# A change to a kernel

A Trainium2 kernel in raw Bass. Each change is traced through the code before it is run; then its result is given, and at the end why.

## The inputs

The reference program's inputs, by name, type and shape:

~~~text
x: float32 [2, 1024, 256]
ctx_1024: float32 [2, 77, 256]
L0_attn_Wq: float32 [256, 256]
L0_attn_bq: float32 [256]
L0_attn_Wk: float32 [256, 256]
L0_attn_bk: float32 [256]
L0_attn_Wv: float32 [256, 256]
L0_attn_bv: float32 [256]
L0_attn_Wo: float32 [256, 256]
L0_attn_bo: float32 [256]
L0_xattn_wq: float32 [256, 256]
L0_xattn_bq: float32 [256]
L0_xattn_wk: float32 [256, 256]
L0_xattn_bk: float32 [256]
L0_xattn_wv: float32 [256, 256]
L0_xattn_bv: float32 [256]
L0_xattn_wo: float32 [256, 256]
L0_xattn_bo: float32 [256]
L0_ffn_wg: float32 [256, 8]
L0_ffn_w1: float32 [8, 256, 1024]
L0_ffn_b1: float32 [8, 1024]
L0_ffn_w2: float32 [8, 1024, 256]
L0_ffn_b2: float32 [8, 256]
L1_attn_Wq: float32 [256, 256]
L1_attn_Wk: float32 [256, 256]
L1_attn_Wv: float32 [256, 256]
L1_attn_Wo: float32 [256, 256]
L1_xattn_Wq: float32 [256, 256]
L1_xattn_bq: float32 [256]
L1_xattn_Wk: float32 [256, 256]
L1_xattn_bk: float32 [256]
L1_xattn_Wv: float32 [256, 256]
L1_xattn_bv: float32 [256]
L1_xattn_Wh: float32 [256, 256]
L1_xattn_bh: float32 [256]
L1_ffn_q_node_w: float32 [15, 256]
L1_ffn_q_node_b: float32 [15]
L1_ffn_q_w1: float32 [16, 256, 64]
L1_ffn_q_b1: float32 [16, 64]
L1_ffn_q_w2: float32 [16, 64, 256]
L1_ffn_q_b2: float32 [16, 256]
L1_ffn_k_node_w: float32 [15, 256]
L1_ffn_k_node_b: float32 [15]
L1_ffn_k_w1: float32 [16, 256, 64]
L1_ffn_k_b1: float32 [16, 64]
L1_ffn_k_w2: float32 [16, 64, 256]
L1_ffn_k_b2: float32 [16, 256]
L1_ffn_v_node_w: float32 [15, 256]
L1_ffn_v_node_b: float32 [15]
L1_ffn_v_w1: float32 [16, 256, 64]
L1_ffn_v_b1: float32 [16, 64]
L1_ffn_v_w2: float32 [16, 64, 256]
L1_ffn_v_b2: float32 [16, 256]
~~~

## The kernel

This version passes the check below. Parts that the changes do not touch are left out, as marked.

~~~python
from contextlib import ExitStack
import concourse.bass as bass
from concourse import mybir
F32 = mybir.dt.float32
BF16 = mybir.dt.bfloat16
U32 = mybir.dt.uint32
ALU = mybir.AluOpType
ACT = mybir.ActivationFunctionType
AX = mybir.AxisListType
P = 128
B, S, D = 2, 1024, 256
N = B * S
NT = N // P
KD = D // P
H, DH = 16, 16
G = H // 4
L = 77
CH = 512
NCH = N // CH
EPS = 1e-5
E_, C_, F_ = 8, N // 8, 1024
NLEAF, LEAFW, NNODE = 16, 64, 15
VW = DH + 1
VROW = H * VW + 15
STACK = 96
# ... lines 26 to 32 left out
PARTS = 4
class Stage:
    def __init__(self, name, keys, ternary=False, rope=False, quant=False, bias=True, mixed=False, index=0):
        self.name, self.keys, self.ternary, self.rope = name, keys, ternary, rope
        self.quant, self.bias, self.index = quant, bias, index
# ... lines 38 to 43 left out
        self.early, self.fill = (6, 3) if self.cross else (8, 3)
        self.kch = 1 if self.cross else keys // CH
        items, late = [], []
        for gi in range(B * G):
# ... lines 48 to 61 left out
        for n, it in enumerate(items):
# ... lines 63 to 66 left out
        for it in items:
# ... lines 68 to 73 left out
SELF0 = Stage("self0", S, ternary=True, quant=True, index=0)
CROSS0 = Stage("cross0", L, index=1)
SELF1 = Stage("self1", S, rope=True, bias=False, index=3)
CROSS1 = Stage("cross1", L, mixed=True, index=4)
ATTN = (SELF0, CROSS0, SELF1, CROSS1)
def units(a):
    out = [("k", 0, hh, 0, B * L) for hh in range(KD)] if a.cross else []
    for b in range(B):
        for hh in range(KD):
            for which in "q" if a.cross else "qk":
                out += [(which, b, hh, b * S + c, CH) for c in range(0, S, CH)]
    return out
def pool_marks(a):
    return 4 if a.index < 2 else 8
def weight_loads(a):
    return 4 + 4 * a.bias + a.cross
# ... lines 90 to 96 stand in the diff
        "tern_sum": 2 * a.ternary, "tern_tot": 2 * a.ternary, "wready": 1 * a.ternary,
        "ymax": 1 * a.quant, "ygmax": 1 * a.quant,
    }
    for i in range(PARTS):
        c[f"st{i}"] = 16 * len(range(i, nu, PARTS))
# ... lines 102 to 108 left out
def decoder_kernel(nc, d, out, upto=UPTO):
    ctx = ExitStack()
    with ctx:
        def sb(name, shape, dt=F32):
            return ctx.enter_context(nc.sbuf_tensor(name, shape, dt))
        def sem(name):
            return ctx.enter_context(nc.semaphore(name))
        x = sb("x", [P, NT, D])
        norm = sb("norm", [P, 2 * NT * D])
        xn = norm[:, 0:NT * D].rearrange("p (t n) -> p t n", t=NT)
        xn_t = norm[:, NT * D:].rearrange("p (k n) -> p k n", k=KD)
# ... lines 120 to 127 left out
        ve = sb("ve", [P, NT])
        sd = sb("sd", [P, NT])
        rstd = sb("rstd", [P, NT])
        tmp_r = sb("tmp_r", [P, NT])
        y_max = sb("y_max", [P, 4])
# ... lines 133 to 138 stand in the diff
        def cut(words, dt=F32):
            a = arena[:, top[0]:top[0] + words]
            top[0] += words
            assert top[0] <= AW, top[0]
            return a if dt == F32 else a.bitcast(dt)
# ... lines 144 to 162 left out
        proj = [cut(CH) for _ in range(2)]
        rest = [cut(CH) for _ in range(2)]
        roped = [cut(CH) for _ in range(2)]
        parts = [cut(3 * CH // 2, BF16).rearrange("p (s n) -> p s n", s=3) for _ in range(PARTS)]
        mx_raw = cut(2 * 32).rearrange("p (k n) -> p k n", k=2)
        mx = cut(2 * 32).rearrange("p (k n) -> p k n", k=2)
# ... lines 169 to 171 left out
        ctxn = [cut(D) for _ in range(2)]
        ctxn_t = [cut(D).rearrange("p (k n) -> p k n", k=KD) for _ in range(2)]
        ahead = top[0]
        cos_t = cut(S)
        sin_t = cut(S)
# ... lines 177 to 179 left out
        y_all = cut(NT * D).rearrange("p (t n) -> p t n", t=NT)
# ... lines 181 to 188 left out
        tern_a = cut(4)
        tern_c = cut(4)
# ... lines 191 to 197 stand in the diff
        onehot = cut(NT * E_).rearrange("p (t e) -> p t e", t=NT)
        before = (NT - 1) * E_
        onehot_pad = cut((before + NT * E_) // 2, BF16)
# ... lines 201 to 207 left out
        g_val = cut(NT)
# ... lines 209 to 213 left out
        w1e = [cut(KD * F_).rearrange("p (k n) -> p k n", k=KD) for _ in range(2)]
        w2e = [cut((F_ // P) * D).rearrange("p (k n) -> p k n", n=D) for _ in range(2)]
        disp = [cut(2 * D).rearrange("p (s n) -> p s n", s=2) for _ in range(2)]
        disp_t = [cut(KD * C_).rearrange("p (k n) -> p k n", k=KD) for _ in range(2)]
        hid = [cut((F_ // P) * C_).rearrange("p (k n) -> p k n", n=C_) for _ in range(2)]
        eo = [cut(2 * D).rearrange("p (s n) -> p s n", s=2) for _ in range(2)]
        back = cut(NT * D).rearrange("p (t n) -> p t n", t=NT)
        zero = back
        assert top[0] <= ahead
        top[0] = ahead
        w1e.insert(0, cut(KD * F_).rearrange("p (k n) -> p k n", k=KD))
        w2e.insert(0, cut((F_ // P) * D).rearrange("p (k n) -> p k n", n=D))
        go = cut(NT * 48).rearrange("p (t n) -> p t n", t=NT)
# ... lines 227 to 234 stand in the diff
        leaf_b = [cut(F_ // 2, BF16) for _ in range(3)]
        fb1 = cut(3 * (F_ // P)).rearrange("p (i n) -> p i n", i=3)
# ... lines 237 to 251 left out
        ps = ctx.enter_context(nc.psum_tensor("ps", [P, 8, CH], F32))
# ... lines 253 to 258 left out
        disp_d = dram("disp_d", [N, D])
# ... lines 260 to 263 left out
        s_rotary = sem("s_rotary")
# ... lines 265 to 267 left out
        s_pool0 = sem("s_pool0")
# ... lines 269 to 272 left out
        def vlink(v, ins):
            nv[0] += 1
            ins.then_inc(ev, 1)
            v.wait_ge(ev, nv[0])
        def alink(a, ins):
            na[0] += 1
            ins.then_inc(ea, 1)
            a.wait_ge(ea, na[0])
        def per_stage(*names):
            return {n: [sem(f"{n}{i}") for i in range(6)] for n in names}
        s_ln = per_stage("ln_var", "ln_sd", "ln_xn", "ln_tp", "ln_ev")
# ... lines 284 to 292 stand in the diff
        for a, qp, kp in zip(ATTN, q_parts, k_parts):
            AT[a.index] = (a, s, dict(base), qp, kp)
# ... lines 295 to 300 left out
        def scalar_done(eng, n):
            if n in AT:
                eng.wait_ge(s["cev"], AT[n][2]["cev"] + NT)
            elif n == 2:
                eng.wait_ge(m["hev"], E_ * F_ // P)
        block = ctx.enter_context(nc.Block())
        @block.tensor
        def _(pe):
            def layer_norm(n):
                for u in range(NT // 2):
                    pe.wait_ge(s_ln["ln_xn"][n], 2 * u + 2)
                    if u >= 2:
                        pe.wait_ge(s_ln["ln_ev"][n], u - 1)
                    for k in range(KD):
                        for t in range(2):
# ... lines 316 to 321 stand in the diff
                    pe.wait_ge(s["tern_sum"], o["tern_sum"] + 1)
# ... lines 323 to 327 left out
                pe.wait_ge(s_w[a.index], 16 * weight_loads(a))
                pe.wait_ge(s_ln["ln_ev"][a.index], NT // 2)
                done = [0]
                def max_items(upto_):
                    while done[0] < min(upto_, len(a.items)):
# ... lines 333 to 344 left out
                        else:
# ... lines 346 to 351 left out
                            if a.cross:
                                for j in range(4):
                                    mm = pe.matmul(ps[:, bank, j * L:(j + 1) * L],
                                                   q_ring[slot][0:STACK, j, qt * P:(qt + 1) * P],
                                                   keys(a, gi, j, 0, L)[0:STACK], start=True, stop=True)
                            else:
                                mm = pe.matmul(ps[:, bank, :], q_ring[slot][0:STACK, j, qt * P:(qt + 1) * P],
                                               keys(a, gi, j, kc * CH, CH)[0:STACK],
                                               start=True, stop=True)
                        mm.then_inc(s["mi"], 1)
                        done[0] += 1
                for u, (which, b, hh, c, w) in enumerate(units(a)):
                    if u >= 2:
                        pe.wait_ge(s["pj_act"], o["pj_act"] + u - 1)
                    src = xn_t if which == "q" else (ctx_t if a.cross else xn_t)
                    for k in range(KD):
                        mm = pe.matmul(ps[:, u % 2, 0:w], wts[which][:, k, hh * P:(hh + 1) * P],
                                       src[:, k, c:c + w], start=(k == 0), stop=(k == KD - 1))
# ... lines 370 to 376 stand in the diff
                nv_t = B if a.cross else NT
                for t in range(nv_t):
                    if t >= 2:
                        pe.wait_ge(s["vev"], o["vev"] + t - 1)
                    elif t == 0:
                        pe.wait_ge(s["pj_act"], o["pj_act"] + len(units(a)))
                    for k in range(KD):
                        lhs = ctx_t[:, k, t * L:(t + 1) * L] if a.cross else xn_t[:, k, t * P:(t + 1) * P]
                        mm = pe.matmul(ps[0:a.krows, t % 2, 0:D], lhs, wts["v"][:, k, :],
                                       start=(k == 0), stop=(k == KD - 1))
                    mm.then_inc(s["vpj"], 1)
# ... lines 388 to 399 left out
                        pe.wait_ge(s["oev"], o["oev"] + n // a.ktiles)
# ... lines 401 to 452 left out
                def project(t):
# ... lines 454 to 458 left out
                    for k in range(KD):
                        mm = pe.matmul(ps[:, 6 + t % 2, 0:D], ctxn_t[t % 2][:, k, :], wts["o"][:, k, :],
# ... lines 461 to 470 left out
            def rotate(a, s, o, u):
                pe.wait_ge(s["pj_act"], o["pj_act"] + u + 1)
                if u >= 2:
                    pe.wait_ge(s["pj_roped"], o["pj_roped"] + u - 1)
                w = units(a)[u][4]
                pe.matmul(ps[:, 2 + u % 2, 0:w], rot[:, :], proj[u % 2][:, 0:w], start=True, stop=True)\
                  .then_inc(s["pj_rot"], 1)
# ... lines 478 to 489 stand in the diff
                                   onehot_pad[:, before - k * E_:before - k * E_ + NT * E_],
                                   start=(k == 0), stop=(k == NT - 1))
                mm.then_inc(m["cum"], 1)
                def turn(e):
# ... lines 494 to 496 left out
                    for k in range(KD):
                        for c in range(2):
                            mm = pe.transpose(ps[:, 0, k * C_ + c * P:k * C_ + (c + 1) * P],
                                              disp[e % 2][:, c, k * P:(k + 1) * P], ident[:, :])
                    mm.then_inc(m["tp"], 1)
                turn(0)
                for e in range(E_):
                    pe.wait_ge(m["dt"], e + 1)
                    pe.wait_ge(m[f"w1_{e % 3}"], 32 * (e // 3 + 1))
                    for ht in range(F_ // P):
# ... lines 507 to 509 left out
                        for k in range(KD):
                            mm = pe.matmul(ps[:, 1 + u % 3, 0:C_], w1e[e % 3][:, k, ht * P:(ht + 1) * P],
                                           disp_t[e % 2][:, k, :], start=(k == 0), stop=(k == KD - 1))
                        mm.then_inc(m["h"], 1)
                    if e + 1 < E_:
                        turn(e + 1)
                    pe.wait_ge(m["hev"], (e + 1) * (F_ // P))
                    for c in range(2):
                        v = 2 * e + c
                        if v >= 2:
                            pe.wait_ge(m["yev"], v - 1)
                        for ht in range(F_ // P):
                            mm = pe.matmul(ps[:, 6 + v % 2, 0:D], hid[e % 2][:, ht, c * P:(c + 1) * P],
                                           w2e[e % 3][:, ht, :], start=(ht == 0), stop=(ht == F_ // P - 1))
                        mm.then_inc(m["y"], 1)
# ... lines 525 to 537 stand in the diff
                        pe.wait_ge(f["selt"], u - 1)
                        pe.wait_ge(f["nselt"], u - 1)
                    for t in range(4):
                        mm = pe.transpose(ps[0:96, 4 + u % 2, t * P:(t + 1) * P], sel[:, 4 * u + t, :], ident[:, :])
                    mm.then_inc(f["tp"], 1)
                pe.wait_ge(f["selt"], NT // 4)
                pe.wait_ge(f["nselt"], NT // 4)
                pe.wait_ge(f["ndev"], 3)
# ... lines 546 to 620 left out
            for n in range(upto):
# ... lines 622 to 624 left out
                if n in AT:
                    a, s, o, _, _ = AT[n]
# ... lines 627 to 632 left out
        def _(act):
            def layer_norm(n):
                act.wait_ge(s_ln["ln_var"][n], 1)
                act.activation(sd[:, :], ve[:, :], ACT.Sqrt).then_inc(s_ln["ln_sd"][n], 1)
                for u in range(NT // 2):
                    act.wait_ge(s_ln["ln_tp"][n], u + 1)
                    bank = ps[:, u % 2, :].rearrange("p (k n) -> p k n", k=KD)
                    if n == 5:
                        for k in range(KD):
                            ins = act.activation(
                                xn_t[:, k, :].rearrange("p (b t r) -> p t b r", b=B, r=64)[:, 2 * u:2 * u + 2],
                                bank[:, k, :].rearrange("p (t b r) -> p t b r", t=2, b=B), ACT.Copy)
                        ins.then_inc(s_ln["ln_ev"][n], 1)
                        continue
# ... lines 647 to 652 stand in the diff
                    if u >= 2:
                        act.wait_ge(s["split"], o["split"] + u - 1)
                    if a.rope:
# ... lines 656 to 661 stand in the diff
                            i = u % PARTS
                            act.wait_ge(s[f"st{i}"], o[f"st{i}"] + 16 * (u // PARTS))
                        act.activation(parts[u % PARTS][:, 0, 0:w], ps[:, u % 2, 0:w], ACT.Identity, bias=bias)\
# ... lines 665 to 670 stand in the diff
                    gi, qc = divmod(i, S // CH)
                    b, g = divmod(gi, G)
                    act.wait_ge(s["pv"], o["pv"] + (i + 1) * a.ktiles)
                    act.activation(o_t[:, g, b * S + qc * CH:b * S + (qc + 1) * CH], ps[:, 4, :], ACT.Copy)\
                       .then_inc(s["oev"], 1)
                for n in range(total):
                    if n >= 2:
                        act.wait_ge(s["pv"], o["pv"] + n - 1)
                    for pr in range(2):
                        act.wait_ge(s["sc"], o["sc"] + 2 * n + pr + 1)
                        act.activation(probs[n % 2][0:a.krows, 2 * pr:2 * pr + 2, :],
                                       ps[0:a.krows, 2 * pr:2 * pr + 2, :], ACT.Exp, scale=scale)\
                           .then_inc(s["ex"], 1)
# ... lines 684 to 693 left out
            def experts():
                act.wait_ge(m["b2"], 32)
                act.wait_ge(m["ex_in"], 1)
                act.activation(gl[:, :, :], gm[:, :, :], ACT.Exp).then_inc(m["ex"], 1)
                for e in range(E_):
                    for ht in range(F_ // P):
# ... lines 700 to 702 left out
                            act.wait_ge(m["y"], 2 * (e - 1))
# ... lines 704 to 710 stand in the diff
                       .then_inc(f["selt"], 1)
                hu = yu = 0
                for i in range(3):
                    for c in range(NCH):
                        for ht in range(F_ // P):
# ... lines 716 to 718 left out
                            act.activation(fh[:, ht, :], ps[:, 5 + hu % 3, :], ACT.Relu, bias=fb1[:, i, ht:ht + 1])\
                               .then_inc(f["hev"], 1)
# ... lines 721 to 744 left out
        def _(dve):
            def stat(n, t):
                return dve.bn_stats(stats[:, t, :], x[:, t, :])
# ... lines 748 to 793 left out
            def attention(a, s, o):
# ... lines 795 to 803 left out
                def max_item(n, it):
# ... lines 805 to 823 left out
                    else:
# ... lines 825 to 829 left out
                        ins = dve.scalar_tensor_tensor(row_rest[0:32, :], ps[0:32, bank, 0:P], -1.0, rp[:, 0, :],
                                                       ALU.mult, ALU.subtract)
                        ins.then_inc(s["mfree"], 1)
# ... lines 833 to 836 left out
                def max_items(upto_):
# ... lines 838 to 867 stand in the diff
                    dve.wait_ge(s["vpj"], o["vpj"] + t + 1)
                    dst = va[0:a.krows, t, 0:H * VW].rearrange("p (h n) -> p h n", n=VW)[:, :, 0:DH]
                    src = ps[0:a.krows, t % 2, 0:D].rearrange("p (h n) -> p h n", n=DH)
                    if a.bias:
                        ins = dve.tensor_tensor(dst, src, wts["bv"][0:a.krows, :].rearrange("p (h n) -> p h n", n=DH), ALU.add)
                    else:
                        ins = dve.tensor_copy(dst, src)
                    ins.then_inc(s["vev"], 1)
                    max_items(done[0] + a.fill)
                max_items(len(a.items))
                n_st = a.index
                def normalise(t):
                    dve.wait_ge(s["otp"], o["otp"] + t + 1)
                    view = ps[:, t % 2, :].rearrange("p (h n) -> p h n", n=32)
                    if a.mixed:
                        vlink(dve, dve.reciprocal(rec[t % 2][:, :], view[:, :, DH]))
                        rows = ctx_rows[:, 4 * (t // 4):4 * (t // 4) + 4, 4 * DH * (t % 4):4 * DH * (t % 4 + 1)]
                        for i in range(4):
                            ins = dve.tensor_tensor(rows[:, :, i * DH:(i + 1) * DH], view[:, 4 * i:4 * i + 4, 0:DH],
                                                    rec[t % 2][:, 4 * i:4 * i + 4].unsqueeze(2)
                                                    .broadcast_to([P, 4, DH]), ALU.mult)
                        ins.then_inc(s["ocx"], 1)
# ... lines 890 to 896 left out
                def finish(t):
                    dve.wait_ge(s["yp"], o["yp"] + t + 1)
                    y = ps[:, 6 + t % 2, 0:D]
                    if a.quant:
                        ins = dve.tensor_tensor(y_all[:, t, :], y, wts["bo"], ALU.add)
# ... lines 902 to 910 left out
                    dve.tensor_tensor(x[:, t, :], x[:, t, :], y, ALU.add).then_inc(s["yev"], 1)
# ... lines 912 to 926 left out
            def quantise(s, o):
                dve.tensor_reduce(y_max[:, 0:1], tmp_r[:, :], AX.X, ALU.max).then_inc(s["ymax"], 1)
# ... lines 929 to 943 stand in the diff
                dve.wait_ge(m["w"], 16)
                lg = ps[:, 4, 0:NT * E_].rearrange("p (t e) -> p t e", e=E_)
                def wide(v):
                    return v.unsqueeze(2).broadcast_to([P, NT, E_])
                dve.memset(onehot_pad[:, 0:before], 0.0)
                vlink(dve, dve.tensor_reduce(g_max[:, :], lg, AX.X, ALU.max))
                dve.tensor_tensor(gm[:, :, :], lg, wide(g_max[:, :]), ALU.subtract).then_inc(m["ex_in"], 1)
                dve.wait_ge(m["ex"], 1)
# ... lines 952 to 975 left out
                def take(e):
                    dve.wait_ge(m["tp"], e + 1)
# ... lines 978 to 982 left out
                for e in range(E_):
                    if e + 1 < E_:
                        take(e + 1)
                    for c in range(2):
                        v = 2 * e + c
                        dve.wait_ge(m["y"], v + 1)
                        if e >= 2 and c == 0:
# ... lines 990 to 1005 stand in the diff
                    dve.tensor_copy(leaf_b[i][0:96, :], leaf_f[0:96, :]).then_inc(f["ndev"], 1)
                dve.wait_ge(f["nd"], 1)
# ... lines 1008 to 1014 stand in the diff
                vlink(dve, dve.tensor_scalar(path[0][:, :, 0:1], g3[:, :, 0:1], -1.0, 1.0, ALU.mult, ALU.add))
                for lv in range(1, 4):
# ... lines 1017 to 1024 left out
                    last = dve.tensor_tensor(ch[:, :, :, 0], par, ch[:, :, :, 1], ALU.subtract)
# ... lines 1026 to 1044 left out
                                dve.tensor_copy(fv[:, 4 * c + t, :], ps[:, yu % 2, 0:D]).then_inc(f["yev"], 1)
# ... lines 1046 to 1074 left out
            for t in range(NT):
                last = stat(0, t)
            vlink(dve, last)
            for n in range(upto):
                layer_norm(n)
                if n in AT:
                    a, s, o, _, _ = AT[n]
                    attention(a, s, o)
                elif n == 2:
# ... lines 1084 to 1090 stand in the diff
                if n in AT:
                    a, s, o, _, _ = AT[n]
                    if n == 3:
                        pool.wait_ge(m["xadd"], NT)
                    if n in (0, 3):
                        pool.memset(va[:, :, :], 1.0).then_inc(s_pool0, 1)
# ... lines 1097 to 1102 stand in the diff
                            pool.dma_start(q_ring[gi % a.ring][STACK + r:STACK + r + 1, :, :]
                                           .rearrange("p j (q n) -> p (j q) n", n=P),
                                           row_parts[0:32, gi % 2, r, :]).then_inc(s[f"rl{gi % a.ring}"], 16)
                    if a.quant:
                        pool.wait_ge(s["ymax"], o["ymax"] + 1)
                        pool.partition_all_reduce(y_max[:, 1:2], y_max[:, 0:1], P, bass.bass_isa.ReduceOp.max)\
                            .then_inc(s["ygmax"], 1)
                elif n == 2:
                    pool.wait_ge(s_ln["ln_xn"][n], 1)
                    scalar_done(pool, n - 1)
                    pool.memset(zero[:, :, :], 0.0).then_inc(m["zero"], 1)
                    pool.wait_ge(m["zero"], 1)
                    pool.dma_start(disp_d.rearrange("(p r) n -> p (r n)", p=P),
                                   zero.rearrange("p t n -> p (t n)")).then_inc(m["zeroed"], 16)
                    pool.wait_ge(m["zeroed"], 16)
                    pool.wait_ge(m["slots"], 1)
                    for t in range(NT):
                        pool.indirect_dma_start(
                            disp_d, bass.IndirectOffsetOnAxis(ap=slot_put[:, t:t + 1], axis=0), xn[:, t, :], None,
                            bounds_check=N - 1, oob_is_err=False).then_inc(m["put"], 16)
                    pool.wait_ge(m["st0"], 16 * E_ // 2)
                    pool.wait_ge(m["st1"], 16 * E_ // 2)
# ... lines 1125 to 1131 stand in the diff
                w, to, done_ = d[a.name], weights_of[a.index], s_w[a.index]
                for c in "qkvo":
                    sp.dma_start(to[c][:, :, :], w["w" + c].rearrange("(k p) n -> p k n", p=P)).then_inc(done_, 16)
                if a.bias:
                    sp.dma_start(to["bq"], w["bq"]).then_inc(done_, 16)
                    sp.dma_start(to["bk"], w["bk"]).then_inc(done_, 16)
                    sp.dma_start(to["bv"], w["bv"].unsqueeze(0).broadcast_to([P, D])).then_inc(done_, 16)
                    sp.dma_start(to["bo"], w["bo"].unsqueeze(0).broadcast_to([P, D])).then_inc(done_, 16)
                if a.cross:
                    sp.dma_start(ctx_t[:, :, :], d["ctx_t"].rearrange("(k p) n -> p k n", p=P)).then_inc(done_, 16)
            def expert_weights(e):
# ... lines 1143 to 1146 left out
                sp.dma_start(w2e[e % 3][:, :, :], d["moe"]["w2"][e].rearrange("(k p) n -> p k n", p=P))\
                  .then_inc(m[f"w1_{e % 3}"], 16)
            def tree_weights(i):
                sp.dma_start(fw1[i % 2][:, :, :], d["fff"][f"w1{i}"].rearrange("(k p) n -> p k n", p=P))\
                  .then_inc(f[f"wl{i % 2}"], 16)
# ... lines 1152 to 1162 stand in the diff
                    a, s, o, qp, kp = AT[n]
                    if n:
                        sp.wait_ge(s_ln["ln_xn"][n], 1)
# ... lines 1166 to 1168 left out
                    if a.rope:
                        sp.dma_start(cos_t, d["c_cos"]).then_inc(s_rotary, 16)
                        sp.dma_start(sin_t, d["c_sin"]).then_inc(s_rotary, 16)
# ... lines 1172 to 1178 left out
                    def store(u):
                        which, b, hh, c, w_ = us[u]
# ... lines 1181 to 1215 left out
                    if a.mixed:
                        sp.wait_ge(s_xmix, 16)
                        for b in range(B):
                            sp.dma_start(x[64 * b:64 * b + 64, :, :],
                                         x_d[b * S:(b + 1) * S, :].rearrange("(t r) n -> r t n", r=64))\
                              .then_inc(s_xmix, 16)
                    for gi in range(a.ring, B * G):
                        load(gi)
                elif n == 2:
# ... lines 1225 to 1231 stand in the diff
                                 w["b2"].rearrange("(a e) n -> a (e n)", a=1).broadcast_to([P, E_ * D]))\
                      .then_inc(m["b2"], 16)
                    def tokens(e):
                        if e >= 2:
                            sp.wait_ge(m["tp"], e - 1)
                        sp.dma_start(disp[e % 2][:, :, :],
                                     disp_d[e * C_:(e + 1) * C_, :].rearrange("(c p) n -> p c n", p=P))\
                          .then_inc(m[f"dl{e % 2}"], 16)
                    for e in range(1, 3):
                        expert_weights(e)
                    attention_weights(CROSS1)
                    sp.wait_ge(m["put"], 16 * NT)
                    tokens(0)
                    tokens(1)
                    for e in range(E_):
                        if e + 2 < E_:
                            tokens(e + 2)
                        sp.wait_ge(m["yev"], 2 * e + 2)
                        sp.dma_start(eo_d[e * C_:(e + 1) * C_, :].rearrange("(c p) n -> p c n", p=P), eo[e % 2][:, :, :])\
                          .then_inc(m[f"st{e % 2}"], 16)
                        if e + 3 < E_:
                            expert_weights(e + 3)
                else:
# ... lines 1255 to 1262 stand in the diff
                    for i in range(3):
                        if i:
                            sp.wait_ge(f["ndev"], i)
                        sp.dma_start(leaf_f[0:96, :], d["c_leaf"][i]).then_inc(f["leafc"], 16)
                    sp.wait_ge(s_ln["ln_xn"][n], NT)
# ... lines 1268 to 1270 left out
                    for i in range(3):
                        if i == 2:
                            sp.wait_ge(s_xback, 16 * B)
                            sp.dma_start(x[:, :, :], x_mixed_d.rearrange("(t p) n -> p t n", p=P))\
                              .then_inc(s_xback, 16)
# ... lines 1276 to 1284 stand in the diff
    c["c_tri"] = np.triu(np.ones((P, P), np.float32))
    c["c_rev8"] = np.tile((E_ - np.arange(E_)).astype(np.float32), (P, NT))
# ... lines 1287 to 1313 left out
    for st, (w, b, cs) in names.items():
# ... lines 1315 to 1321 left out
    nodes, node_b = np.zeros((D, 48), np.float32), np.zeros(48, np.float32)
    b2 = np.zeros((96, 3, D), np.float32)
# ... lines 1324 to 1348 left out
~~~

## The check

Each version is built for the chip and then run in the instruction-level simulator with its race detector on. The run must end, and the outputs must be finite and agree with the reference within bounds. A version can fail by a data race, a semaphore race, a deadlock, NaN or inf, wrong values, a read of memory that it has not written, or a refusal by the build. The simulator fills memory that was never written with NaN and refuses most reads of bytes that still belong to an earlier tile. The race detector takes semaphore waits and drains, with what follows from them, as order. Queue order serves between TensorE's matmuls and transposes, except in the row-tile case below; on another engine it does not order a compute instruction's write after an earlier compute instruction's read, whatever the distance. It also counts as data races, when nothing orders them, two engines on one PSUM bank and 32-partition quadrant, reads included; two matmuls from different row tiles of one tiling mode into one bank and quadrant; and two Pool instructions in which different Q7 cores both read or both write the same 16 partitions, the cores being counted from each operand's start partition. A wait on an engine's compute instruction covers its earlier compute instructions. Most reads of SBUF or PSUM bytes last written under another tensor's name are refused, padding included.

## Change 1, to the kernel above

~~~diff
--- before.py
+++ after.py
@@ -90,7 +90,7 @@
 def step_counts(a):
     nu, tiles, steps, groups = len(units(a)), B if a.cross else NT, B * G * a.steps, B * G
     c = {
-        "pj": nu, "pj_act": nu, "split": nu, "hi": 0 if a.rope else nu,
+        "pj": nu, "pj_act": nu, "split": nu, "hi": nu, "pj_cos": nu * a.rope,
         "pj_rot": nu * a.rope, "pj_roped": nu * a.rope,
         "vpj": tiles, "vev": tiles, "sc": 2 * steps, "ex": 2 * steps, "pv": steps, "oev": B * G * (S // CH),
         "mi": len(a.items), "mfree": len(a.items), "mxr": 0 if a.cross else groups, "rows": groups,
@@ -133,6 +133,9 @@
         tri_f = sb("tri_f", [P, P])
         rev8_c = sb("rev8_c", [P, NT * E_])
         rev8 = rev8_c[:, :].rearrange("p (t e) -> p t e", t=NT)
+        wg = sb("wg", [P, KD, E_])
+        nodes = sb("nodes", [P, KD, 48])
+        node_b = sb("node_b", [P, 48])
         AW = 36864
         arena = sb("arena", [P, AW])
         top = [0]
@@ -191,7 +194,6 @@
         top[0] = 0
         ff_bias = cut(E_ * F_ // P)
         b2_all = cut(E_ * D).rearrange("p (e n) -> p e n", e=E_)
-        wg = cut(KD * E_).rearrange("p (k n) -> p k n", k=KD)
         gl = cut(NT * E_).rearrange("p (t e) -> p t e", t=NT)
         gm = cut(NT * E_).rearrange("p (t e) -> p t e", t=NT)
         gt = cut(NT * E_).rearrange("p (t e) -> p t e", t=NT)
@@ -227,8 +229,6 @@
         sel_t = cut(N)
         nsel_t = cut(N // 2, BF16)
         top[0] = 0
-        nodes = cut(KD * 48).rearrange("p (k n) -> p k n", k=KD)
-        node_b = cut(48)
         path = [cut(NT * 3 * (2 << n)).rearrange("p (a n) -> p a n", n=2 << n) for n in range(3)]
         sel = cut(NT * 96).rearrange("p (t n) -> p t n", t=NT)
         leaf_f = cut(F_)
@@ -284,9 +284,10 @@
         s = {n: sem("attn_" + n) for n in step_counts(SELF0)}
         m = {n: sem("moe_" + n) for n in (
             "w", "lg", "ex_in", "ex", "oh", "cum", "slots", "zero", "zeroed", "put", "w1_0", "w1_1", "w1_2", "dl0", "dl1",
-            "tp", "dt", "h", "hev", "y", "yev", "get", "b2", "st0", "st1", "xadd")}
+            "tp", "dt", "h", "hev", "y", "yev", "b2", "st0", "st1", "xadd")}
+        m.update({f"get{i}": sem(f"moe_get{i}") for i in range(4)})
         f = {n: sem("fff_" + n) for n in (
-            "w", "nd", "ndev", "sel", "tp", "selt", "nselt", "wl0", "wl1", "h", "hev", "y", "yev", "sc", "mx", "ex",
+            "w", "nodes", "nd", "ndev", "sel", "tp", "selt", "nselt", "wl0", "wl1", "h", "hev", "y", "yev", "sc", "mx", "ex",
             "ptp", "ptev", "ptev_v", "o", "oev", "leafc")}
         s_out = sem("s_out")
         AT, base = {}, {n: 0 for n in s}
@@ -316,6 +317,32 @@
                             mm = pe.transpose(ps[:, u % 2, (k * 2 + t) * P:(k * 2 + t + 1) * P],
                                               xn[:, 2 * u + t, k * P:(k + 1) * P], ident[:, :])
                     mm.then_inc(s_ln["ln_tp"][n], 1)
+                    if n == 2 and u:
+                        gate_scores(u - 1)
+                    if n == 5 and u:
+                        node_scores(u - 1)
+            def gate_scores(u):
+                pe.wait_ge(s_ln["ln_ev"][2], u + 1)
+                if u == 0:
+                    pe.wait_ge(m["w"], 16)
+                for t in (2 * u, 2 * u + 1):
+                    for k in range(KD):
+                        mm = pe.matmul(ps[:, 4, t * E_:(t + 1) * E_], xn_t[:, k, t * P:(t + 1) * P], wg[:, k, :],
+                                       start=(k == 0), stop=(k == KD - 1))
+                if u == NT // 2 - 1:
+                    mm.then_inc(m["lg"], 1)
+            def node_scores(u):
+                pe.wait_ge(s_ln["ln_ev"][5], u + 1)
+                if u == 0:
+                    pe.wait_ge(f["nodes"], 32)
+                for b in range(B):
+                    t = b * (NT // 2) + u
+                    for k in range(KD):
+                        mm = pe.matmul(ps[:, 2 + t // 8, (t % 8) * 48:(t % 8) * 48 + 48],
+                                       xn_t[:, k, t * P:(t + 1) * P], nodes[:, k, :],
+                                       start=(k == 0), stop=(k == KD - 1))
+                if u == NT // 2 - 1:
+                    mm.then_inc(f["nd"], 1)
             def attention(a, s, o):
                 wts = weights_of[a.index]
                 if a.ternary:
@@ -370,7 +397,7 @@
                     mm.then_inc(s["pj"], 1)
                     if a.rope and u >= 1:
                         rotate(a, s, o, u - 1)
-                    if u >= a.early:
+                    if u > a.early:
                         max_items(done[0] + a.fill)
                 if a.rope:
                     rotate(a, s, o, len(units(a)) - 1)
@@ -478,12 +505,7 @@
             def experts():
                 n = 2
                 pe.wait_ge(s_ln["ln_ev"][n], NT // 2)
-                pe.wait_ge(m["w"], 16)
-                for t in range(NT):
-                    for k in range(KD):
-                        mm = pe.matmul(ps[:, 4, t * E_:(t + 1) * E_], xn_t[:, k, t * P:(t + 1) * P], wg[:, k, :],
-                                       start=(k == 0), stop=(k == KD - 1))
-                mm.then_inc(m["lg"], 1)
+                gate_scores(NT // 2 - 1)
                 pe.wait_ge(m["oh"], 1)
                 for k in range(NT):
                     mm = pe.matmul(ps[:, 5, 0:NT * E_], (ones_b if k else tri_b)[:, :],
@@ -525,13 +547,8 @@
             def leaves():
                 n = 5
                 pe.wait_ge(s_ln["ln_ev"][n], NT // 2)
-                pe.wait_ge(f["w"], 16 * 6)
-                for t in range(NT):
-                    for k in range(KD):
-                        mm = pe.matmul(ps[:, 2 + t // 8, (t % 8) * 48:(t % 8) * 48 + 48],
-                                       xn_t[:, k, t * P:(t + 1) * P], nodes[:, k, :],
-                                       start=(k == 0), stop=(k == KD - 1))
-                mm.then_inc(f["nd"], 1)
+                pe.wait_ge(f["w"], 16 * 4)
+                node_scores(NT // 2 - 1)
                 pe.wait_ge(f["sel"], 1)
                 for u in range(NT // 4):
                     if u >= 2:
@@ -647,6 +664,13 @@
                     act.activation(xn_t[:, :, 2 * u * P:(2 * u + 2) * P], bank, ACT.Copy)\
                        .then_inc(s_ln["ln_ev"][n], 1)
             def attention(a, s, o):
+                def high_part(u):
+                    act.wait_ge(s["pj_roped"], o["pj_roped"] + u + 1)
+                    if u >= PARTS:
+                        i = u % PARTS
+                        act.wait_ge(s[f"st{i}"], o[f"st{i}"] + 16 * (u // PARTS))
+                    w = units(a)[u][4]
+                    act.activation(parts[u % PARTS][:, 0, 0:w], roped[u % 2][:, 0:w], ACT.Copy).then_inc(s["hi"], 1)
                 act.wait_ge(s_w[a.index], 16 * weight_loads(a))
                 for u, (which, b, hh, c, w) in enumerate(units(a)):
                     act.wait_ge(s["pj"], o["pj"] + u + 1)
@@ -656,6 +680,8 @@
                         if u >= 2:
                             act.wait_ge(s["pj_roped"], o["pj_roped"] + u - 1)
                         act.activation(proj[u % 2][:, 0:w], ps[:, u % 2, 0:w], ACT.Copy).then_inc(s["pj_act"], 1)
+                        if u:
+                            high_part(u - 1)
                     else:
                         bias = weights_of[a.index]["b" + which][:, hh:hh + 1]
                         if u >= PARTS:
@@ -665,6 +691,8 @@
                            .then_inc(s["hi"], 1)
                         act.activation(proj[u % 2][:, 0:w], ps[:, u % 2, 0:w], ACT.Identity, bias=bias)\
                            .then_inc(s["pj_act"], 1)
+                if a.rope:
+                    high_part(len(units(a)) - 1)
                 total = B * G * a.steps
                 scale = DH ** -0.5
                 def copy_sums(i):
@@ -704,7 +732,7 @@
                         act.activation(hid[e % 2][:, ht, :], ps[:, 1 + u % 3, 0:C_], ACT.Relu,
                                        bias=ff_bias[:, u:u + 1]).then_inc(m["hev"], 1)
             def leaves():
-                act.wait_ge(f["w"], 16 * 6)
+                act.wait_ge(f["w"], 16 * 4)
                 for u in range(NT // 4):
                     act.wait_ge(f["tp"], u + 1)
                     act.activation(sel_t[0:96, u * CH:(u + 1) * CH], ps[0:96, 4 + u % 2, :], ACT.Copy)\
@@ -838,30 +866,32 @@
                     for n in range(done[0], min(upto_, len(a.items))):
                         max_item(n, a.items[n])
                         done[0] = n + 1
-                for u, (which, b, hh, c, w) in enumerate(units(a)):
-                    pt = parts[u % PARTS]
-                    full = proj[u % 2][:, 0:w]
-                    dve.wait_ge(s["pj_act"], o["pj_act"] + u + 1)
+                def turn_halves(u):
+                    w, c0 = units(a)[u][4], units(a)[u][3] % S
+                    full, r = roped[u % 2][:, 0:w], rest[u % 2][:, 0:w]
+                    dve.wait_ge(s["pj_rot"], o["pj_rot"] + u + 1)
+                    vlink(dve, dve.tensor_tensor(r, ps[:, 2 + u % 2, 0:w], sin_t[:, c0:c0 + w], ALU.mult))
+                    dve.wait_ge(s["pj_cos"], o["pj_cos"] + u + 1)
+                    dve.tensor_tensor(full, full, r, ALU.add).then_inc(s["pj_roped"], 1)
+                def split(u):
+                    w, pt = units(a)[u][4], parts[u % PARTS]
+                    full, r = (roped if a.rope else proj)[u % 2][:, 0:w], rest[u % 2][:, 0:w]
                     if a.rope:
-                        c0 = c % S
-                        dve.wait_ge(s["pj_rot"], o["pj_rot"] + u + 1)
-                        if u >= PARTS:
-                            i = u % PARTS
-                            dve.wait_ge(s[f"st{i}"], o[f"st{i}"] + 16 * (u // PARTS))
-                        dve.tensor_tensor(roped[u % 2][:, 0:w], full, cos_t[:, c0:c0 + w], ALU.mult)
-                        vlink(dve, dve.tensor_tensor(rest[u % 2][:, 0:w], ps[:, 2 + u % 2, 0:w],
-                                                     sin_t[:, c0:c0 + w], ALU.mult))
-                        full = roped[u % 2][:, 0:w]
-                        ins = dve.tensor_tensor(full, full, rest[u % 2][:, 0:w], ALU.add)
-                        ins.then_inc(s["pj_roped"], 1)
                         dve.wait_ge(s["pj_roped"], o["pj_roped"] + u + 1)
-                        vlink(dve, dve.tensor_copy(pt[:, 0, 0:w], full))
                     else:
-                        dve.wait_ge(s["hi"], o["hi"] + u + 1)
-                    r = rest[u % 2][:, 0:w]
+                        dve.wait_ge(s["pj_act"], o["pj_act"] + u + 1)
+                    dve.wait_ge(s["hi"], o["hi"] + u + 1)
                     vlink(dve, dve.tensor_tensor(r, full, pt[:, 0, 0:w], ALU.subtract))
                     vlink(dve, dve.tensor_copy(pt[:, 1, 0:w], r))
                     dve.tensor_tensor(pt[:, 2, 0:w], r, pt[:, 1, 0:w], ALU.subtract).then_inc(s["split"], 1)
+                nu = len(units(a))
+                for u in range(nu):
+                    if a.rope:
+                        if u == 0:
+                            turn_halves(0)
+                        if u + 1 < nu:
+                            turn_halves(u + 1)
+                    split(u)
                     if u >= a.early:
                         max_items(done[0] + a.fill)
                 for t in range(B if a.cross else NT):
@@ -929,15 +959,17 @@
                 dve.wait_ge(s["ygmax"], o["ygmax"] + 1)
                 vlink(dve, dve.tensor_scalar(y_max[:, 2:3], y_max[:, 1:2], 1.0 / QMAX, 1e-8, ALU.mult, ALU.max))
                 vlink(dve, dve.reciprocal(y_max[:, 3:4], y_max[:, 2:3]))
-                for t in range(NT):
-                    y, z = y_all[:, t, :], xn[:, t, :]
+                for i in range(2):
+                    r = slice(i * NT // 2, (i + 1) * NT // 2)
+                    y, z, xr = (v[:, r, :].rearrange("p t n -> p (t n)") for v in (y_all, xn, x))
                     vlink(dve, dve.tensor_scalar(z, y, y_max[:, 3:4], ROUND, ALU.mult, ALU.add))
                     vlink(dve, dve.tensor_scalar(z, z, -ROUND, QMAX, ALU.add, ALU.min))
                     vlink(dve, dve.tensor_scalar(z, z, -QMAX, y_max[:, 2:3], ALU.max, ALU.mult))
                     vlink(dve, dve.tensor_tensor(z, z, y, ALU.subtract))
                     vlink(dve, dve.tensor_tensor(z, y, z, ALU.add))
-                    vlink(dve, dve.tensor_tensor(x[:, t, :], x[:, t, :], z, ALU.add))
-                    last = stat(1, t)
+                    vlink(dve, dve.tensor_tensor(xr, xr, z, ALU.add))
+                    for t in range(i * NT // 2, (i + 1) * NT // 2):
+                        last = stat(1, t)
                 vlink(dve, last)
             def experts():
                 dve.wait_ge(m["lg"], 1)
@@ -990,16 +1022,18 @@
                             dve.wait_ge(m[f"st{e % 2}"], 16 * (e // 2))
                         dve.tensor_tensor(eo[e % 2][:, c, :], ps[:, 6 + v % 2, 0:D], b2_all[:, e, :], ALU.add)\
                            .then_inc(m["yev"], 1)
-                dve.wait_ge(m["get"], 16 * NT)
-                for t in range(NT):
-                    dve.scalar_tensor_tensor(x[:, t, :], back[:, t, :], g_val[:, t:t + 1], x[:, t, :],
-                                             ALU.mult, ALU.add).then_inc(m["xadd"], 1)
-                for t in range(NT):
-                    dve.wait_ge(m["xadd"], t + 1)
-                    last = stat(3, t)
+                for i in range(4):
+                    dve.wait_ge(m[f"get{i}"], 16 * 4)
+                    for t in range(4 * i, 4 * i + 4):
+                        dve.scalar_tensor_tensor(x[:, t, :], back[:, t, :], g_val[:, t:t + 1], x[:, t, :],
+                                                 ALU.mult, ALU.add).then_inc(m["xadd"], 1)
+                    for t in range(4 * i, 4 * i + 4):
+                        dve.wait_ge(m["xadd"], t + 1)
+                        last = stat(3, t)
                 vlink(dve, last)
             def leaves():
-                dve.wait_ge(f["w"], 16 * 6)
+                dve.wait_ge(f["w"], 16 * 4)
+                dve.wait_ge(f["nodes"], 32)
                 dve.memset(sel[:, :, :], 0.0)
                 for i in range(3):
                     dve.wait_ge(f["leafc"], 16 * (i + 1))
@@ -1008,7 +1042,7 @@
                 for a in range(2):
                     vlink(dve, dve.tensor_tensor(
                         go[:, 8 * a:8 * a + 8, :], ps[:, 2 + a, 0:384].rearrange("p (t n) -> p t n", n=48),
-                        node_b.unsqueeze(1).broadcast_to([P, 8, 48]), ALU.add))
+                        node_b[:, :].unsqueeze(1).broadcast_to([P, 8, 48]), ALU.add))
                 vlink(dve, dve.tensor_scalar(go[:, :, :], go[:, :, :], 0.0, None, ALU.is_ge))
                 g3 = go.rearrange("p t (i n) -> p (t i) n", n=16)
                 vlink(dve, dve.tensor_copy(path[0][:, :, 1:2], g3[:, :, 0:1]))
@@ -1084,7 +1118,6 @@
                     experts()
                 else:
                     leaves()
-            dve.memset(tmp_r[:, 0:1], 0.0).then_inc(s_out, 1)
         @block.gpsimd
         def _(pool):
             for n in range(upto):
@@ -1097,6 +1130,14 @@
                         for i in range(3):
                             pool.wait_ge(s_pool0, 4 * (n // 3) + i + 1)
                             pool.memset(k_stack[i][STACK:STACK + 3, :, :], 1.0).then_inc(s_pool0, 1)
+                    if a.rope:
+                        pool.wait_ge(s_rotary, 32)
+                        for u, (_, _, _, c, w) in enumerate(units(a)):
+                            pool.wait_ge(s["pj_act"], o["pj_act"] + u + 1)
+                            if u >= 2:
+                                pool.wait_ge(s["split"], o["split"] + u - 1)
+                            pool.tensor_tensor(roped[u % 2][:, 0:w], proj[u % 2][:, 0:w],
+                                               cos_t[:, c % S:c % S + w], ALU.mult).then_inc(s["pj_cos"], 1)
                     for gi in range(B * G):
                         pool.wait_ge(s["rows"], o["rows"] + gi + 1)
                         for r in range(3):
@@ -1125,7 +1166,7 @@
                     for t in range(NT):
                         pool.indirect_dma_start(
                             back[:, t, :], None, eo_d, bass.IndirectOffsetOnAxis(ap=slot_get[:, t:t + 1], axis=0),
-                            bounds_check=N - 1, oob_is_err=False).then_inc(m["get"], 16)
+                            bounds_check=N - 1, oob_is_err=False).then_inc(m[f"get{t // 4}"], 16)
         @block.sync
         def _(sp):
             def attention_weights(a):
@@ -1152,11 +1193,14 @@
                 sp.dma_start(fw2[i % 2][:, :, :], d["fff"][f"w2{i}"].rearrange("(k p) n -> p k n", p=P))\
                   .then_inc(f[f"wl{i % 2}"], 16)
             sp.dma_start(x[:, :, :], d["x"].rearrange("(t p) n -> p t n", p=P)).then_inc(s_x, 16)
+            attention_weights(SELF0)
             for t_, n_ in ((ident, "c_ident"), (rot, "c_rot"), (ones, "c_ones"), (tri_f, "c_tri")):
                 sp.dma_start(t_[:, :], d[n_]).then_inc(s_const, 16)
             sp.dma_start(rev8_c[:, :], d["c_rev8"]).then_inc(s_const, 16)
-            attention_weights(SELF0)
             attention_weights(CROSS0)
+            sp.dma_start(wg[:, :, :], d["moe"]["wg"].rearrange("(k p) n -> p k n", p=P)).then_inc(m["w"], 16)
+            sp.dma_start(nodes[:, :, :], d["fff"]["nodes"].rearrange("(k p) n -> p k n", p=P)).then_inc(f["nodes"], 16)
+            sp.dma_start(node_b[:, :], d["fff"]["node_b"].unsqueeze(0).broadcast_to([P, 48])).then_inc(f["nodes"], 16)
             expert_weights(0)
             for n in range(upto):
                 if n in AT:
@@ -1225,7 +1269,6 @@
                     sp.wait_ge(s_ln["ln_xn"][n], 1)
                     scalar_done(sp, n - 1)
                     w = d["moe"]
-                    sp.dma_start(wg[:, :, :], w["wg"].rearrange("(k p) n -> p k n", p=P)).then_inc(m["w"], 16)
                     sp.dma_start(ff_bias, w["b1"]).then_inc(m["b2"], 16)
                     sp.wait_ge(m["b2"], 16)
                     sp.dma_start(b2_all.rearrange("p e n -> p (e n)"),
@@ -1255,8 +1298,6 @@
                     sp.wait_ge(s_ln["ln_xn"][n], 1)
                     scalar_done(sp, n - 1)
                     w = d["fff"]
-                    sp.dma_start(nodes[:, :, :], w["nodes"].rearrange("(k p) n -> p k n", p=P)).then_inc(f["w"], 16)
-                    sp.dma_start(node_b, w["node_b"].unsqueeze(0).broadcast_to([P, 48])).then_inc(f["w"], 16)
                     sp.dma_start(fb2[0:96, :, :], w["b2"]).then_inc(f["w"], 16)
                     for i in range(3):
                         sp.dma_start(fb1[:, i, :], w[f"b1{i}"]).then_inc(f["w"], 16)
@@ -1276,9 +1317,11 @@
                             sp.wait_ge(f["y"], 2 * NCH)
                         if i:
                             tree_weights(i)
-            sp.wait_ge(s_out, 1)
-            sp.dma_start(out.rearrange("(t p) n -> p t n", p=P), x[:, :, :]).then_inc(s_out, 16)
-            sp.wait_ge(s_out, 17)
+            for i in range(4):
+                sp.wait_ge(f["oev"], 4 * i + 4)
+                sp.dma_start(out.rearrange("(t p) n -> p t n", p=P)[:, 4 * i:4 * i + 4, :],
+                             x[:, 4 * i:4 * i + 4, :]).then_inc(s_out, 16)
+            sp.wait_ge(s_out, 16 * 4)
 def _constants():
     import numpy as np
     c = {"c_ident": np.eye(P, dtype=np.float32), "c_ones": np.ones((P, P), np.float32)}
~~~

### Trace

1. Hunks in order.
- Counts: `hi` becomes `nu` for every stage; new semaphore `pj_cos`.
- `wg`, `nodes`, `node_b` leave the arena and become SBUF tensors.
- `get` splits into `get0..3`; `f["nodes"]` is new.
- PE: `gate_scores` (bank 4) and `node_scores` (banks 2, 3) run inside `layer_norm`; `u >= a.early` becomes `u > a.early`.
- ACT: `high_part` copies `roped` into `parts[..][:, 0]`; waits on `f["w"]` drop to 64.
- DVE: the loop splits into `turn_halves` and `split`; `quantise` works in halves; the expert tail works in fours; the final memset on `s_out` goes.
- Pool: cos multiply into `roped`; gathers increment `get{t // 4}`.
- SP: loads reordered, three loads moved to the start, four output stores gated by `f["oev"]`.

2. Rope pipeline (SELF1, nu = 2·2·2·2 = 16, w = 512). Is there a cycle?
- ACT order: proj(0), proj(1), high(0), proj(2), high(1), … proj(15), high(14), high(15).
- proj(u) waits `pj` u+1, `split` u-1, `pj_roped` u-1. high(u) waits `pj_roped` u+1.
- DVE order: turn(0), turn(1), split(0), turn(2), split(1), …
- turn(1) needs rotate(1) and cos(1). PE issues rotate(1) after the matmuls of u=2, which wait `pj_act` ≥ 1; rotate(1) waits `pj_act` ≥ 2, given by proj(1), which waits only `pj`. cos(1) waits `pj_act` ≥ 2. Met.
- split(0) needs `hi` ≥ 1: high(0) needs turn(0), done.
- turn(2) needs rotate(2), hence proj(2), which needs split(0), earlier on DVE. The PE matmuls of u=3 need `pj_act` ≥ 2. Met.
- Trip u=7: turn(8) needs proj(8), which needs split(6), and ACT passes high(6) first, needing turn(6). All earlier.
- Last: rotate(15) and high(15) follow their loops. Without the max items no cycle forms.

3. Max items. DVE at the end of trip `early` consumes `fill` items and needs `mi` from PE. PE now issues its first batch at u = early+1 = 9, after the matmuls of 9 (`pj_act` ≥ 8) and rotate(8). Both need proj(8), which needs split(6): earlier than DVE's trip 8. Batch k on PE comes at trip 9+k, after the matmuls needing proj(7+k) and rotate(8+k) needing proj(8+k), which needs split(6+k). DVE waits for it after split(8+k). PE may wait on `mfree` of earlier batches; DVE reaches batch k-1 after turn(8+k), needing rotate(8+k), issued before PE's batch k. No cycle. PE is one batch behind at loop end: DVE at trip 15 wants 24 items, PE issued 21. PE then passes rotate(15) and the v loop. The v loop at t=2 waits `vev` ≥ 1, which DVE gives only after its u loop. Whether PE calls `max_items` within the v loop before t=2 lies in lines 388 to 399, left out. What the items wait on (stores, ring loads) is also left out. The deciding lines are not printed, so this stays open as a possible deadlock.

4. `roped[u % 2]`. Pool's cos(u) writes after `split` ≥ u-1, so after split(u-2), which read that slot and waited `hi` ≥ u-1, covering high(u-2). turn(u) waits `pj_cos` u+1 before its add. high(u) and split(u) wait `pj_roped` u+1. All ordered. For u=0, 1 Pool follows `pj_act`, which follows this stage's PE work.

5. `proj[u % 2]`. ACT overwrites it at u after `pj_roped` ≥ u-1. That add waited `pj_cos` and `pj_rot` of u-2, so both readers are covered. Consecutive Pool multiplies use 128 partitions from partition 0 on every operand, so each core keeps its own 16 partitions. All three operands are SBUF, legal for GPSIMD.

6. `rest[u % 2]`. turn(u+1) writes `r` as its first instruction: `vlink(dve, dve.tensor_tensor(r, ps[:, 2 + u % 2, 0:w], sin_t…))`. The previous DVE engine instruction, for trips below `early`, is the end of split(u-1): `dve.tensor_tensor(pt[:, 2, 0:w], r, pt[:, 1, 0:w], ALU.subtract).then_inc(s["split"], 1)`, which reads `rest[(u-1) % 2]`, the same slot, with no vlink. Example: split(0) reads rest[0], then turn(2) writes rest[0]. Does a wait order them? turn(2) waits `pj_rot` ≥ 3. rotate(2) waits `pj_act` ≥ 3. proj(2) on ACT waits `act.wait_ge(s["split"], o["split"] + u - 1)`, i.e. split ≥ 1, which is that very instruction. The chain closes it. In general turn(v) follows rotate(v), proj(v), split(v-2). Inside split(u), the write to `r` follows turn(u)'s add, which read it; `dve.wait_ge(s["pj_roped"], … u + 1)` orders that.

7. `parts`. The store wait moves from DVE to high(u). split(u) writes planes 1 and 2 after `hi` ≥ u+1, which follows that wait. `hi` base: SELF0 16, CROSS0 its own count, SELF1 now increments 16 times and counts 16. Consistent. The DVE wait on `s_rotary` for `sin_t` is not removed by the diff; turn(0) multiplies by `sin_t` before `pj_cos`, as the old code read it before any such link; lines 795 to 803 are left out.

8. PSUM banks 2, 3 in rope: rotate(u) waits `pj_roped` u-1, whose add follows the vlinked read. The banks of the max items are left out; DVE's turn(u+1) reads bank 2 or 3 while PE may write items, the same pairing of banks in a shifted order. Not decidable from the printed lines.

9. `gate_scores(u)` reads `xn_t` columns of tiles 2u, 2u+1 after `ln_ev[2]` ≥ u+1, the copy that writes them. Bank 4's earlier reader is `copy_sums`, which precedes the `ln_ev` copies on ACT; a wait covers earlier instructions. Groups use disjoint 8 columns, each closed before the next `start`; the Trainium skill, PSUM — Partial Sum Buffer, states that a first matmul clears bits and not data. Transposes use banks 0, 1. u = 0..6 run in `layer_norm`, 7 in `experts`, incrementing `lg` once.

10. `node_scores(u)` reads tiles u and 8+u. ACT at n=5 writes columns b·1024 + t·64 + r for t = 2u, 2u+1: b·1024 + 128u to +128, exactly tile 8b+u. Banks 2 (b=0) and 3 (b=1), columns 48u. Earlier readers of banks 2, 3 include CROSS1's Exp on ACT (covered by `ln_ev`) and DVE reads preceding `ln_xn`. `f["w"]`: fb2 plus three fb1 gives 64; `f["nodes"]` 32. Both agree.

11. New tensors: 64 + 384 + 192 = 640 bytes per partition; the total cannot be formed. Each is written once by DMA under its own name before its waits. Removing the cuts shifts later cuts down by 16 and 144 words, so overlaps with earlier-stage buffers shift; those orderings depend on omitted lines.

12. `quantise`: each half is 8·256 contiguous elements; every op is vlinked; `stat` follows the `x` update. Second half's first write to `xn` is disjoint from the stats' reads. Expert tail: `get{i}` reaches 64 from four gathers, waited in full; `xadd` counts 1..16 in order; tiles disjoint.

13. Output: store i waits `f["oev"]` ≥ 4i+4. Where `oev` is incremented and whether it follows the final update of `x` tiles is left out (1046 to 1074). `s_out` reaches 64. The removed memset carried only the end-of-DVE signal.

14. Forecast. No fault follows from printed lines. The riskiest new access, turn(u+1) writing `rest`, is closed by ACT's wait on `split` through proj and rotate. Open risks are the lag of PE's max items at the v loop and the meaning of `oev`. A pass is expected.

Verdict before the run: it passes the check (chance of passing: 62 in 100).

### Result

The version failed with a data race.

~~~text
RaceCondition: Serialization hazard (Pool instruction with Q7 core 0 writing SBUF partitions 96-111 then Pool instruction with Q7 core 6 writing SBUF partitions 96-111): the earlier instruction is Pool instruction #96 and engine Pool is only synchronized with Pool instructions through #95 when the current instruction issues; two Q7 cores both reading, or both writing, the same 16 SBUF partitions at the same time can corrupt data and hang the Pool engine (seen on trn2 hardware). Make the Pool engine wait for the earlier instruction's completion before it issues the current one.
Earlier instruction:
I-16680 :  PL Memset wait:S[s_pool0]>=7 out=[dt.bfloat16@arena_set+7098368:[[73728, 3], [1, 4096]]] mode=Const constant=16256  update:S[s_pool0]++1
Current instruction:
I-16683 :  PL TensorTensor wait:S[attn_pj_act]>=27 out=[dt.float32@arena_set+23024:[[36864, 128], [1, 512]]] in=[dt.float32@arena_set+20976:[[36864, 128], [1, 512]], dt.float32@arena_set+28816:[[36864, 128], [1, 512]]] op=AluOpType.mult  update:S[attn_pj_cos]++1
~~~

## Trying a fix

The message pairs two Pool writes with no order between them. The earlier is a memset on `s_pool0` >= 7, that is 4 * (3 // 3) + 2 + 1: SELF1's third `k_stack` memset. It starts at partition `STACK` = 96, so Q7 core 0 serves 96-111. The current one is the new cos multiply; `attn_pj_act` >= 27 is a base of 16 + 10 plus 1, so u = 0. It starts at partition 0, so core 6 serves 96-111. Its waits on `s_rotary` and `pj_act` do not cover that memset; no Pool line waits for the eighth `s_pool0` mark. Change 1 set this off by adding the multiply. Pool must wait for 8, `pool_marks(a)`, once before the loop; step 5 compared only the multiplies with each other. No other printed pair has the slip.

~~~diff
--- before.py
+++ after.py
@@ -1132,4 +1132,5 @@
                             pool.memset(k_stack[i][STACK:STACK + 3, :, :], 1.0).then_inc(s_pool0, 1)
                     if a.rope:
+                        pool.wait_ge(s_pool0, pool_marks(a))
                         pool.wait_ge(s_rotary, 32)
                         for u, (_, _, _, c, w) in enumerate(units(a)):
~~~

At SELF1 `pool_marks(a)` is 8, and the four memsets of stage 0 and four of stage 3 give exactly 8, so the wait ends and covers the third `k_stack` memset before any multiply. It waits only on earlier Pool work, so it adds no cycle and no space. What remains is a second fault hidden so far, likely in the later rope overlap, the `oev` gate of the stores or the left-out lines. A pass is more likely than not. Chance of passing: 77 in 100.

The patched version passed the check.

The run confirms the cause and the one-line repair: the check passes, though the patched version was not run on a chip. The wait cures the fault. It holds the first multiply until the third memset is complete, so it gives up only that overlap, which was the hazard; every hunk of change 1 stays. The second fault that the forecast feared did not show. No other printed place needs mending.

## Why change 1 failed

The deciding rule comes from the check and the message: cores count from each operand's start partition. Two different starts can therefore put different cores on the same 16 partitions, even in different buffers. In the original kernel only ring DMAs followed these memsets on Pool at `n == 3`, each behind a `rows` wait, so no Pool compute instruction came next.

The message reports corruption and hangs on trn2. The Trainium skill, GPSIMD Engine Reference, agrees that consecutive Pool instructions are no barrier between cores.

The trace in hindsight. Step 5 stopped short with a sentence that is true of the multiplies alone: "Consecutive Pool multiplies use 128 partitions from partition 0 on every operand, so each core keeps its own 16 partitions." It never looked at the Pool instruction before the first one, although that memset is printed directly above the new block and `STACK = 96` is printed too.

Step 4's "For u=0, 1 Pool follows `pj_act`" ordered Pool after other engines, not after its own memset. Step 14's "No fault follows from printed lines" is false. Step 3's "Both need proj(8)" is also wrong, without consequence: the matmuls of 9 wait for `pj_act` ≥ 8 and so need only proj(7), and only rotate(8) needs proj(8).

The counts of steps 3 (24 against 21) and 11 (640 bytes) hold. The trace named no second fault. The deadlock left open in step 3 did not occur: the patched version ran to its end. The bank question of step 8 and the `oev` question of step 13 brought no failure there either.

To carry over. When a compute instruction is added to Pool, compare the start partitions of its operands with those of the Pool compute instructions before and after it, whatever tensors they touch. Where different cores would both read, or both write, the same 16 partitions, check that Pool waits for the earlier instruction's completion before it issues the later one, through that instruction's own semaphore, through a wait that follows from it, or through an explicit drain.
